# A change to a kernel

A Trainium2 kernel in raw Bass. Each change is traced through the code before it is run; then its result is given, and at the end why.

## The inputs

From the reference program:

~~~python
kernel_name = 'mk_flamingo_gated_d4_seqx_r8_16d327'
~~~

The reference program's inputs, by name, type and shape:

~~~text
x: float32 [4, 512, 128]
ctx_1024: float32 [4, 77, 128]
mask_SxS2_bk0: bool [512, 77]
mask_BxS2_ik0: int32 [4, 77]
mask_BxS2_if1: int32 [4, 77]
g_xattn: float32 [4]
g_ffn: float32 [4]
L0_xattn_Wq: float32 [128, 128]
L0_xattn_bq: float32 [128]
L0_xattn_Wk: float32 [128, 128]
L0_xattn_bk: float32 [128]
L0_xattn_Wv: float32 [128, 128]
L0_xattn_bv: float32 [128]
L0_xattn_Wo: float32 [128, 128]
L0_xattn_bo: float32 [128]
L0_ffn_Win: float32 [128, 64]
L0_ffn_bin_: float32 [64]
L0_ffn_W1: float32 [64, 16]
L0_ffn_b1: float32 [64, 16]
L0_ffn_W2: float32 [64, 16]
L0_ffn_b2: float32 [64]
L0_ffn_Wout: float32 [64, 128]
L0_ffn_bout: float32 [128]
L1_xattn_Wq: float32 [128, 128]
L1_xattn_bq: float32 [128]
L1_xattn_Wk: float32 [128, 128]
L1_xattn_bk: float32 [128]
L1_xattn_Wv: float32 [128, 128]
L1_xattn_bv: float32 [128]
L1_xattn_Wo: float32 [128, 128]
L1_xattn_bo: float32 [128]
L1_xattn_w1: float32 [64, 3]
L1_xattn_b1: float32 [64]
L1_xattn_w2: float32 [64, 64]
L1_xattn_b2: float32 [64]
L1_xattn_w3: float32 [1, 64]
L1_xattn_b3: float32 [1]
L1_ffn_router_w: float32 [128, 4]
L1_ffn_router_b: float32 [4]
L1_ffn_w1: float32 [4, 128, 512]
L1_ffn_w3: float32 [4, 128, 512]
L1_ffn_w2: float32 [4, 512, 128]
L2_xattn_Wq: float32 [128, 128]
L2_xattn_bq: float32 [128]
L2_xattn_Wk: float32 [128, 128]
L2_xattn_bk: float32 [128]
L2_xattn_Wv: float32 [128, 128]
L2_xattn_bv: float32 [128]
L2_xattn_Wo: float32 [128, 128]
L2_xattn_bo: float32 [128]
L2_ffn_gate_w: float32 [8, 128]
L2_ffn_rms_w: float32 [128]
L2_ffn_W1: float32 [8, 352, 128]
L2_ffn_W2: float32 [8, 352, 128]
L2_ffn_W3: float32 [8, 128, 352]
L3_xattn_W: float32 [128, 128]
L3_xattn_diagonal: float32 [128]
L3_ffn_W_experts: float32 [8, 128, 128]
L3_ffn_b_experts: float32 [8, 128]
L3_ffn_W_router: float32 [8, 128]
L3_ffn_b_router: float32 [8]
~~~

## The kernel

This version passes the check below. Parts that the changes do not touch are left out, as marked.

~~~python
import math
from contextlib import ExitStack
import concourse.bass as bass
from concourse import mybir
F32 = mybir.dt.float32
F32R = mybir.dt.float32r
BF16 = mybir.dt.bfloat16
ALU = mybir.AluOpType
ACT = mybir.ActivationFunctionType
AX = mybir.AxisListType
P = 128
T = 4
N = P * T
B = 4
STREAMS = 2
S2 = 77
H = 16
HD = 8
G = 4
J = H // G
ROOT = float(HD) ** -0.5
OFF = float(2.0 ** 100)
PAD = -3.0e38
# ... lines 24 to 33 left out
EMAX = 8
QK = 96
LG = 16
# ... lines 37 to 46 left out
    def up(self, *key, by=1):
        self.total += by
        self.counts[key] = self.total
        return (self.sem, by)
    def at(self, *key):
        return (self.sem, self.seen[key] if self.seen else 1)
def build(nc, a, out, seen, counts):
    with ExitStack() as ctx:
        sems = []
        def sb(name, shape, dt=F32):
            return ctx.enter_context(nc.sbuf_tensor(name, shape, dt))
# ... lines 58 to 61 left out
        bank = [ctx.enter_context(nc.psum_tensor(f"bank{i}", [P, 512], F32)) for i in range(8)]
        ident = sb("ident", [P, P])
# ... lines 64 to 68 left out
        ones = sb("ones", [P, P])
# ... lines 70 to 78 left out
        bcol = sb("bcol", [P, 3, 2, G])
# ... lines 80 to 96 left out
        m1_w2 = sb("m1_w2", [P, MOE1, F1 // P, P])
        m2_router = sb("m2_router", [P, MOE2])
        m2_rms = sb("m2_rms", [P, 1])
        m2_w1 = sb("m2_w1", [P, MOE2 * F2])
        m2_w2 = sb("m2_w2", [P, MOE2 * F2])
        m2_w3 = sb("m2_w3", [P, MOE2, 3, P])
        m3_router = sb("m3_router", [P, MOE3])
        m3_rb = sb("m3_rb", [1, MOE3])
        m3_w = sb("m3_w", [P, MOE3, P])
# ... lines 106 to 111 stand in the diff
            nat1 = [tmp(f"nat1{i}", [P, P]) for i in range(3)]
            Wq = [tmp(f"Wq{l}", [P, P]) for l in range(3)]
            Wk = [tmp(f"Wk{l}", [P, P]) for l in range(3)]
            nat_in = tmp("nat_in", [P, M0])
            natwo = tmp("natwo", [P, P])
            brow = tmp("brow", [1, 2, 3, P])
            nat3x = tmp("nat3x", [P, P])
            nat_t1 = tmp("nat_t1", [64, 3])
            nat_t2 = tmp("nat_t2", [64, 64])
# ... lines 121 to 135 left out
            zeroed = sig("zeroed")
# ... lines 137 to 230 left out
            def _(pool):
                pool.memset(ident[:], 0.0)
                pool.memset(ones[:], 1.0)
                pool.memset(quad[:], 1.0)
                pool.memset(minus_half[:], -0.5)
                pool.memset(onesb[:], 1.0).then_inc(*zeroed.up("all"))
                pool.wait_ge(*zeroed.at("all"))
                pool.affine_select(out=ident[:], in_=ident[:], compare_op=ALU.not_equal, fill=1.0, base=0,
                                   pattern=[[-1, P]], channel_multiplier=1).then_inc(*const.up("ident"))
                pool.affine_select(out=quad_b[:], in_=quad[:], compare_op=ALU.is_ge, fill=0.0, base=0,
                                   pattern=[[-32, 4], [-HD, J]], channel_multiplier=1).then_inc(*const.up("quad_low"))
# ... lines 242 to 247 stand in the diff
                dve.wait_ge(*landed["mask"].at("all"))
                dve.tensor_copy(mf[:], m8[:]).then_inc(*folded.up("mask8"))
                dve.wait_ge(*folded.at("mask8"))
                dve.tensor_scalar(mf[:], mf[:], -1.0, OFF, ALU.add, ALU.mult).then_inc(*folded.up("mask"))
                dve.wait_ge(*folded.at("mask"))
                dve.tensor_copy(mask_q[:], mf[:])
                dve.wait_ge(*landed["turn"].at("all"))
                dve.tensor_tensor(nat_f0[:, 3, :].rearrange("c (m i) -> c m i", i=I0),
                                  nat_f0[:, 0, :].rearrange("c (m i) -> c m i", i=I0),
                                  nat_bin[:].unsqueeze(2).to_broadcast([C0, M0 // C0, I0]), ALU.mult) \
                    .then_inc(*folded.up("binw"))
                dve.wait_ge(*folded.at("binw"))
                dve.tensor_tensor(nat_f0[:, 3, :], nat_f0[:, 3, :], nat_f0[:, 1, :], ALU.add).then_inc(*folded.up("b1"))
                dve.wait_ge(*const.at("ident"))
                dve.tensor_copy(identb[:], ident[:])
                for pick, e in ((pick1, MOE1), (pick2, MOE2)):
                    dve.tensor_tensor(pick[:], ident[0:2 * e, 0:e], ident[0:2 * e, e:2 * e], ALU.add)
                dve.wait_ge(*const.at("quad"))
                dve.tensor_reduce(hmask[:], quad[:].rearrange("p q j -> p j q"), AX.X, ALU.add)
# ... lines 267 to 275 left out
                for l in range(3):
                    for wide, w in ((WqR, Wq), (WkR, Wk)):
                        dve.tensor_copy(wide[l][:].rearrange("p g (q c) -> p g q c", c=32),
                                        w[l][:].rearrange("p (g c) -> p g c", c=32).unsqueeze(2).to_broadcast([P, G, 4, 32]))
                dve.tensor_copy(f0_in[:].rearrange("p (m i) -> p m i", i=I0), nat_in[:].unsqueeze(2).to_broadcast([P, M0, I0]))
                for c in range(C0):
                    dve.tensor_scalar(f0_out[:, c, :], f0_out[:, c, :], f0_cols[:, 2, c:c + 1], None, ALU.mult)
                dve.wait_ge(*turned.at("columns"))
                dve.tensor_copy(bcol[:], bank[0][:, 0:24].rearrange("p (l i g) -> p l i g", l=3, i=2))
                dve.tensor_tensor(f0_bias[:], bank[0][:, 24:25], f0_bout[:], ALU.add)
                for f, s in enumerate((ROOT / (N * S2), -ROOT / N, 1.0 / (N * (S2 - 1)))):
                    dve.tensor_scalar(t_w1b[:, f, :], bank[1][:, f * 64:(f + 1) * 64], s, None, ALU.mult)
            @block.tensor
            def _(pe):
                pe.wait_ge(*const.at("ident"))
                for i, (load, row) in enumerate(groups):
# ... lines 292 to 298 left out
                    for src, dst, at in row:
                        k, m = src.shape
                        op = pe.transpose(bank[i % 8][0:m, at:at + k], src, ident[0:k, 0:k])
                    op.then_inc(*turned.up(i))
                last = len(groups) - 1
                for i in range(max(0, last - 7), last + 1):
                    pe.wait_ge(*(keptA if i % 2 else keptD).at(i))
                pe.wait_ge(*landed["small"].at("all"))
                for l in range(3):
                    for i in range(2):
                        for g in range(G):
                            c = (l * 2 + i) * G + g
                            for q in range(4):
                                pe.matmul(bank[0][32 * q:32 * q + 32, c:c + 1], brow[0:1, i, l, 32 * g:32 * g + 32],
                                          ones[0:1, 0:1], start=True, stop=True, tile_position=(0, 32 * q))
                pe.matmul(bank[0][:, 24:25], f0_wout[:], f0_b2[:], start=True, stop=True)
                for f in range(3):
                    op = pe.matmul(bank[1][:, f * 64:(f + 1) * 64], ident[0:3, f:f + 1].to_broadcast([3, P]), t_w1T[:], start=True, stop=True)
                op.then_inc(*turned.up("columns"))
        main(nc, a, out, dict(locals()))
def main(nc, a, out, v):
    ctx, sb, sig, bank = v["ctx"], v["sb"], v["sig"], v["bank"]
    ident, identb = v["ident"], v["identb"]
    quad, hmask, ones, onesb, minus_half, gates_col = (v[n] for n in (
        "quad", "hmask", "ones", "onesb", "minus_half", "gates_col"))
    WqR, WkR, Wv, Wo, rows, bcol, W3x, diag = (v[n] for n in ("WqR", "WkR", "Wv", "Wo", "rows", "bcol", "W3x", "diag"))
    t_w1b, t_b1, t_b2, t_w2T, t_w3, t_b3 = (v[n] for n in ("t_w1b", "t_b1", "t_b2", "t_w2T", "t_w3", "t_b3"))
    f0_in, f0_out, f0_cols, f0_bias = (v[n] for n in ("f0_in", "f0_out", "f0_cols", "f0_bias"))
# ... lines 327 to 332 stand in the diff
    def two(name, shape, dt=F32):
        return [sb(f"{name}{s}", shape, dt) for s in range(STREAMS)]
    x = two("x", [P, T, P])
    ctxn = two("ctxn", [S2, P])
    ctxT = two("ctxT", [P, S2])
    xf = two("xf", [P, N])
# ... lines 339 to 347 stand in the diff
    mr_i = two("mr_i", [1, 2, S2], mybir.dt.int32)
    mk = two("mk", [S2, 4])
# ... lines 350 to 356 stand in the diff
    gp = two("gp", [P, T, 2 * EMAX])
    gs = two("gs", [P, 2, T])
    gT = two("gT", [2 * EMAX, N], F32R)
    x2r = two("x2r", [P, 2, S2])
    nm3 = two("nm3", [P, T])
    nmT3 = two("nmT3", [1, N])
    xn = sb("xn", [P, T, P])
    Ksp = sb("Ksp", [P, G, S2])
    qsum = sb("qsum", [P, G])
# ... lines 366 to 368 left out
    x1r = [Os[:, s, :] for s in range(STREAMS)]
    rden = sb("rden", [P, G, T, J])
    att = sb("att", [P, T, P])
    attT = sb("attT", [P, N])
    oT = sb("oT", [P, N])
    hb = [sb(f"hb{i}", [P, N]) for i in range(3)]
    xw = [sb(f"xw{i}", [P, N]) for i in range(2)]
    Eb = sb("Eb", [P, 2, J * S2])
    Eq = sb("Eq", [P, 2, J * S2])
# ... lines 378 to 393 stand in the diff
    to_clear = range(mine[0], mine[1] + 1)
    xv = a["x"].rearrange("(i s) (p t) d -> i s p t d", s=STREAMS, t=T)
    ov = out.rearrange("(i s) (p t) d -> i s p t d", s=STREAMS, t=T)
    cv = a["ctx_1024"].rearrange("(i s) k d -> i s k d", s=STREAMS)
    ik = a["mask_BxS2_ik0"].rearrange("(i s) k -> i s k", s=STREAMS)
    jf = a["mask_BxS2_if1"].rearrange("(i s) k -> i s k", s=STREAMS)
    MHA = ("A0", "A1", "A2")
    NS = T * G
    chunks = {"F1": [(e, i, o, m) for e in range(MOE1) for i, (o, m) in enumerate(pieces(F1))],
              "F2": [(e, i, o, m) for e in range(MOE2) for i, (o, m) in enumerate(pieces(F2))]}
    Q0 = 5
    S0 = Q0 + G
    S1 = S0 + NS
    RING = (1, 0, 4)
    def steps_pre(k):
        if k in MHA:
            return S1 + (13 if k == "A1" else 3)
        return 5 if k == "F0" else 11
    def steps_main(k):
        return {"A": H + 4, "F": 0}[k[0]] if k in MHA else {"A3": 3, "F0": C0 + 4, "F3": MOE3 + 3}.get(k) or len(chunks[k]) + 3
# ... lines 414 to 427 left out
    it = ctx.enter_context(nc.Fori(0, B // STREAMS))
    with nc.Block() as block:
        @block.sync
        def _(sp):
            for s in range(STREAMS):
# ... lines 433 to 437 left out
            for s in range(STREAMS):
                sp.wait_ge(*done_x.at(UNITS - STREAMS + s))
                sp.dma_start(ov[it, s], x[s][:]).then_inc(*stored.up(s, by=16))
            sp.wait_ge(*stored.at(STREAMS - 1))
        @block.gpsimd
        def _(pool):
            def pre(u):
                s, k = u % STREAMS, kind(u)
                pool.wait_ge(*mv_s.at(u))
                pool.tensor_scalar_add(rstd[s][:, 0, :], mv[s][:, :, 1], LN_EPS).then_inc(*rs_s.up(u, "eps"))
                pool.wait_ge(*rs_s.at(u, "eps"))
                pool.tensor_tensor(rstd[s][:, 1, :], rstd[s][:, 0, :], minus_half[:], ALU.pow).then_inc(*rs_s.up(u))
                if k == "F2":
                    pool.wait_ge(*rs_s.at(u))
                    pool.tensor_tensor(rstd[s][:, 2, :], rstd[s][:, 1, :], rstd[s][:, 1, :], ALU.mult).then_inc(*rs_s.up(u, "sq"))
                    pool.wait_ge(*rs_s.at(u, "sq"))
                    pool.tensor_tensor(rstd[s][:, 2, :], rstd[s][:, 2, :], mv[s][:, :, 1], ALU.mult).then_inc(*rs_s.up(u, "ms"))
                    pool.wait_ge(*rs_s.at(u, "ms"))
                    pool.tensor_scalar_add(rstd[s][:, 2, :], rstd[s][:, 2, :], RMS_EPS).then_inc(*rs_s.up(u, "ms_eps"))
                    pool.wait_ge(*rs_s.at(u, "ms_eps"))
                    pool.tensor_tensor(rstd[s][:, 3, :], rstd[s][:, 2, :], minus_half[:], ALU.pow).then_inc(*rs_s.up(u, "rms"))
                for i in range(steps_pre(k)):
                    if k == "A1" and S0 + 3 <= i < S1 + 3:
                        n = i - S0 - 3
                        pool.wait_ge(*eexp.at(u, n))
                        if n >= 2:
                            pool.wait_ge(*temp.at(u, "sums", n - 2))
                        pool.tensor_tensor(Eq[:, n % 2, :], Eb[:, n % 2, :], Eb[:, n % 2, :], ALU.mult).then_inc(*esq.up(u, n))
                    yield
# ... lines 467 to 483 stand in the diff
            def pre(u):
                s, k = u % STREAMS, kind(u)
                l = int(k[1])
                def normalized():
                    act.wait_ge(*xT_ps.at(u, T - 1))
                    act.activation(xf[s][:], bank[4][:], ACT.Copy, scale=m2_rms[:, 0:1] if k == "F2" else 1.0) \
                        .then_inc(*xf_s.up(u))
                for i in range(steps_pre(k)):
                    if k in MHA:
                        if i == 1 and k == "A0":
                            act.wait_ge(*ctx_ps.at(s))
                            act.activation(ctxT[s][:], bank[1][:, 0:S2], ACT.Copy).then_inc(*ctx_t.up(s))
                        if i == 3:
                            if u >= 1 and kind(u - 1) == k:
                                act.wait_ge(*kt_s.at(u - 1, J - 1))
# ... lines 499 to 507 stand in the diff
                        if i == 4:
                            normalized()
                        if Q0 < i <= Q0 + G:
# ... lines 511 to 524 stand in the diff
                                                    accum_out=Z[:, 0, t, g * J + j:g * J + j + 1])
                            op.then_inc(*eexp.up(u, n))
                        if i == S1 + 2:
                            act.wait_ge(*nmps.at(u))
                            for g in range(G):
                                act.activation(Qs[s][QK:QK + H, g, :], bank[4][QK:QK + H, :], ACT.Copy).then_inc(*nmT_s.up(u, g))
                        if i == S1 + 6:
                            act.wait_ge(*tps.at(u, 0))
                            act.activation(hid[:, 0, :], bank[0][0:64, 0:H], ACT.Gelu, bias=t_b1[:, 0:1]).then_inc(*tact.up(u, 0))
                        if i == S1 + 8:
                            act.wait_ge(*tps.at(u, 1))
                            act.activation(hid[:, 1, :], bank[1][0:64, 0:H], ACT.Gelu, bias=t_b2[:, 0:1]).then_inc(*tact.up(u, 1))
                        if i == S1 + 11:
                            act.wait_ge(*temp.at(u, "clip"))
                            act.activation(invt[:, 1, :], invt[:, 0, :], ACT.Exp, scale=-1.0).then_inc(*tact.up(u, 2))
# ... lines 540 to 544 left out
                    elif k == "A3":
                        if i == 6:
                            act.wait_ge(*qps.at(u, 0))
                            act.activation(x1r[s], bank[0][:], ACT.Relu).then_inc(*qhi.up(u, 0))
# ... lines 549 to 551 left out
                    elif k in router:
                        E = router[k][2]
                        if i == 7:
                            act.wait_ge(*less.at(u))
                            act.activation(gw[s][:, :, 0:E], gw[s][:, :, 0:E], ACT.Exp).then_inc(*ge.up(u))
                        if i == 10:
                            act.wait_ge(*gps.at(u))
                            act.activation(gT[s][0:2 * E, :], bank[4][0:2 * E, :], ACT.Copy).then_inc(*gT_s.up(u))
                    yield
            def body(u):
                s, k = u % STREAMS, kind(u)
                l = int(k[1])
                if k in MHA:
# ... lines 565 to 569 left out
                    for h in range(H):
# ... lines 571 to 573 left out
                        if l == 1:
                            act.wait_ge(*temp.at(u, "invt"))
                        act.activation(PT[h % NPT][:], bank[(2, 3, 5)[h % 3]][0:S2, :], ACT.Exp,
                                       scale=invt[:, 2, h:h + 1] if l == 1 else ROOT,
                                       bias=mk[s][:, 2:3] if l == 2 else 0.0).then_inc(*pt.up(u, h))
# ... lines 579 to 589 left out
                if k == "A3":
                    act.wait_ge(*st.at(u, 0))
                    act.activation(PT[0][:], bank[2][0:S2, :], ACT.Exp, bias=mk[s][:, 3:4]).then_inc(*pt.up(u, 0))
# ... lines 593 to 596 left out
                if k == "F0":
                    for c in range(C0):
# ... lines 599 to 601 left out
                        act.activation(hb[c % 3][:], bank[(2, 3, 6)[c % 3]][:], ACT.Relu, scale=f0_cols[:, 0, c:c + 1],
                                       bias=f0_cols[:, 1, c:c + 1]).then_inc(*chkA.up(u, c))
# ... lines 604 to 616 left out
                act.activation(oT[:], bank[5][:], ACT.Identity, bias=f0_bias[:, 0:1] if k == "F0" else 0.0) \
# ... lines 618 to 623 left out
        def _(dve):
            def pre(u):
                s, k = u % STREAMS, kind(u)
                l = int(k[1])
                def statistics():
                    if u < STREAMS:
                        dve.wait_ge(*in_x[s].at("all"))
                    else:
                        dve.wait_ge(*done_x.at(u - STREAMS))
                    for t in range(T):
                        dve.bn_stats(stats[s][:, t, :], x[s][:, t, :]).then_inc(*stat_s.up(u, t))
                    for t in range(T):
                        dve.wait_ge(*stat_s.at(u, t))
                        op = dve.bn_aggr(mv[s][:, t, :], stats[s][:, t, :])
                    op.then_inc(*mv_s.up(u))
                def masks():
                    dve.wait_ge(*in_mask[s].at(1, 1))
                    dve.tensor_copy(mk[s][:, 0:1], mk_i[s][:, 0:1])
                    dve.tensor_copy(mk[s][:, 3:4], mk_i[s][:, 1:2])
                    dve.tensor_copy(mr_f[s][:], mr_i[s][:]).then_inc(*msk.up("raw", s))
                    dve.wait_ge(*msk.at("raw", s))
                    dve.tensor_scalar(mk[s][:, 1:2], mk[s][:, 0:1], 0.0, None, ALU.not_equal)
                    dve.tensor_scalar(mk[s][:, 3:4], mk[s][:, 3:4], -1.0, 1.0e4, ALU.add, ALU.mult)
                    dve.tensor_scalar(mr_f[s][:, 0, :], mr_f[s][:, 0, :], 0.0, None, ALU.not_equal).then_inc(*msk.up("kept", s))
                    dve.wait_ge(*msk.at("kept", s))
# ... lines 649 to 655 stand in the diff
                    dve.wait_ge(*rs_s.at(u))
                    if u >= 1:
                        dve.wait_ge(*xT_ps.at(u - 1, T - 1))
                    for t in range(T):
                        dve.tensor_scalar(xn[:, t, :], x[s][:, t, :], mv[s][:, t, 0:1], rstd[s][:, 1, t:t + 1],
                                          ALU.subtract, ALU.mult).then_inc(*xn_s.up(u, t))
                    if k == "F2":
                        for t in range(T):
                            dve.wait_ge(*xn_s.at(u, t))
                            dve.scalar_tensor_tensor(out=x[s][:, t, :], in0=xn[:, t, :], scalar=gates_col[:, 1, 2:3],
                                                     in1=x[s][:, t, :], op0=ALU.mult, op1=ALU.add).then_inc(*xn_s.up(u, t, "x"))
                        dve.wait_ge(*rs_s.at(u, "rms"))
                        for t in range(T):
                            dve.wait_ge(*xn_s.at(u, t, "x"))
                            dve.tensor_scalar(xn[:, t, :], xn[:, t, :], rstd[s][:, 3, t:t + 1], None, ALU.mult) \
# ... lines 671 to 677 stand in the diff
                    for t in range(T):
                        dve.max(top[s][:, t, :], lg[s][:, t, :]).then_inc(*lg_s.up(u, "top", t))
                    dve.wait_ge(*lg_s.at(u, "top", T - 1))
                    dve.tensor_tensor(gw[s][:, :, 0:E], lg[s][:, :, 0:E], top[s][:, :, 0:1].to_broadcast([P, T, E]),
                                      ALU.subtract).then_inc(*less.up(u))
                    dve.memset(top[s][:, :, 2:8], PAD).then_inc(*lg_s.up(u, "two"))
                    dve.wait_ge(*lg_s.at(u, "two"))
                    for t in range(T):
                        dve.match_replace(rep[s][:, t, :], in_to_replace=top[s][:, t, :], in_values=lg[s][:, t, :],
                                          imm_value=-PAD).then_inc(*lg_s.up(u, "rep", t))
                    dve.wait_ge(*lg_s.at(u, "rep", T - 1))
                    dve.tensor_tensor(rep[s][:, :, 0:E], rep[s][:, :, 0:E], lg[s][:, :, 0:E], ALU.not_equal) \
                        .then_inc(*lg_s.up(u, "sel"))
                def weigh_experts(E):
                    dve.wait_ge(*ge.at(u))
                    dve.wait_ge(*lg_s.at(u, "sel"))
                    if k == "F3":
                        dve.tensor_reduce(gs[s][:, 0, :], gw[s][:, :, 0:E], AX.X, ALU.add).then_inc(*lg_s.up(u, "sum"))
                        dve.wait_ge(*lg_s.at(u, "sum"))
                    dve.tensor_tensor(gw[s][:, :, 0:E], gw[s][:, :, 0:E], rep[s][:, :, 0:E], ALU.mult) \
                        .then_inc(*lg_s.up(u, "kept"))
                    dve.wait_ge(*lg_s.at(u, "kept"))
                    if k != "F3":
                        dve.tensor_reduce(gs[s][:, 0, :], gw[s][:, :, 0:E], AX.X, ALU.add).then_inc(*lg_s.up(u, "sum"))
# ... lines 702 to 704 left out
                    dve.tensor_tensor(gw[s][:, :, 0:E], gw[s][:, :, 0:E],
                                      gs[s][:, 1, :].unsqueeze(2).to_broadcast([P, T, E]), ALU.mult) \
                        .then_inc(*lg_s.up(u, "whole"))
                    dve.wait_ge(*lg_s.at(u, "whole"))
                    dve.tensor_copy(gp[s][:, :, 0:E].bitcast(F32R), gw[s][:, :, 0:E]).then_inc(*lg_s.up(u, "high"))
                    dve.wait_ge(*lg_s.at(u, "high"))
                    dve.tensor_tensor(gp[s][:, :, E:2 * E], gw[s][:, :, 0:E], gp[s][:, :, 0:E], ALU.subtract) \
                        .then_inc(*lg_s.up(u, "gates"))
                for i in range(steps_pre(k)):
# ... lines 714 to 719 left out
                    if k in MHA:
                        if i == 4:
                            dve.wait_ge(*ksp.at(u, G - 1))
                            for g in range(G):
                                dve.scalar_tensor_tensor(out=Ksp[32:64, g, :], in0=bank[0][32:64, g * S2:(g + 1) * S2],
                                                         scalar=bcol[32:64, l, 1, g:g + 1], in1=Ksp[32:64, g, :],
                                                         op0=ALU.add, op1=ALU.subtract).then_inc(*klo.up(u, g))
                        if i == 5:
                            dve.wait_ge(*klo.at(u, G - 1))
                            ktv = KT[s][0:QK].rearrange("p (g j) k -> p g j k", j=J)
                            for j in range(J):
                                dve.tensor_scalar(ktv[:, :, j, :], Ksp[0:QK], hmask[0:QK, j:j + 1], None, ALU.mult) \
                                    .then_inc(*kt_s.up(u, j))
                        if Q0 + 2 <= i < Q0 + 2 + G:
                            g = i - Q0 - 2
                            dve.wait_ge(*qhi.at(u, g))
                            dve.scalar_tensor_tensor(out=Qs[s][64:QK, g, :], in0=bank[RING[g % 3]][64:QK, :],
                                                     scalar=bcol[64:QK, l, 0, g:g + 1], in1=Qs[s][64:QK, g, :].bitcast(F32),
                                                     op0=ALU.add, op1=ALU.subtract).then_inc(*qlo.up(u, g))
                        if S0 < i <= S1:
                            n = i - S0 - 1
                            t, g = n // G, n % G
                            dve.wait_ge(*sps.at(u, n))
# ... lines 743 to 758 stand in the diff
                            dve.tensor_reduce(feat[:, 1, :], nm[s][:].rearrange("p t h -> p h t"), AX.X, ALU.add)
                            dve.tensor_tensor(pk[0:QK], qsum[0:QK], ksum[s][0:QK], ALU.mult).then_inc(*temp.up(u, "pk"))
                            dve.wait_ge(*temp.at(u, "inv"))
                            dve.tensor_tensor(zt[:, 1], Z[:, 1], zt[:, 0], ALU.mult).then_inc(*temp.up(u, "z1"))
                            dve.wait_ge(*temp.at(u, "z1"))
                            dve.tensor_tensor(zt[:, 1], zt[:, 1], zt[:, 0], ALU.mult).then_inc(*temp.up(u, "z2"))
                            dve.wait_ge(*temp.at(u, "z2"))
                            dve.tensor_scalar(zt[:, 1], zt[:, 1], 1.0 / S2, None, ALU.subtract).then_inc(*temp.up(u, "z3"))
                            dve.tensor_tensor(feat[:, 0, :].rearrange("p (g j) -> p g j", j=J),
                                              pk[:].unsqueeze(2).to_broadcast([P, G, J]),
                                              quad[:, 0:1, :].to_broadcast([P, G, J]), ALU.mult)
                            dve.wait_ge(*temp.at(u, "z3"))
                            dve.tensor_reduce(feat[:, 2, :], zt[:, 1].rearrange("p t h -> p h t"), AX.X, ALU.add) \
                                .then_inc(*temp.up(u, "feat"))
                        if i == S1 + 10:
                            dve.wait_ge(*tps.at(u, 2))
                            dve.tensor_scalar(invt[:, 0, :], bank[0][0:S2, 0:H], t_b3[:, 0:1], LOG_T_MIN, ALU.add, ALU.max) \
                                .then_inc(*temp.up(u, "low"))
                            dve.wait_ge(*temp.at(u, "low"))
                            dve.tensor_scalar(invt[:, 0, :], invt[:, 0, :], LOG_T_MAX, None, ALU.min).then_inc(*temp.up(u, "clip"))
                        if i == S1 + 12:
                            dve.wait_ge(*tact.at(u, 2))
                            if u >= 1 and kind(u - 1) == k:
                                dve.wait_ge(*pt.at(u - 1, H - 1))
                            dve.tensor_scalar(invt[:, 2, :], invt[:, 1, :], 0.5, None, ALU.mult).then_inc(*temp.up(u, "invt"))
                    elif k == "A3":
                        if i == 5:
                            dve.wait_ge(*x2_s.at(u))
                            dve.tensor_scalar(x2r[s][:, 1, :], x2r[s][:, 0, :], diag[:, 0:1], None, ALU.mult).then_inc(*qlo.up(u, 1))
                        if i == 8:
                            dve.wait_ge(*sps.at(u, 0))
                            dve.tensor_reduce(nm3[s][:], bank[1][:, 0:T * S2].rearrange("p (t k) -> p t k", k=S2), AX.X, ALU.max,
                                              negate=True).then_inc(*nm_s.up(u, 0))
                    elif k in router:
                        E = router[k][2]
                        if i == 6:
                            two_largest(E)
                        if i == 8:
                            weigh_experts(E)
                    yield
            def body(u):
                s, k = u % STREAMS, kind(u)
                l = int(k[1])
                gate = gates_col[:, 0 if k[0] == "A" else 1, l:l + 1]
                def residual(src, after):
                    dve.wait_ge(*after.at(u))
                    dve.scalar_tensor_tensor(out=x[s][:].rearrange("p t d -> p (t d)"), in0=src[:], scalar=gate,
                                             in1=x[s][:].rearrange("p t d -> p (t d)"), op0=ALU.mult, op1=ALU.add) \
                        .then_inc(*done_x.up(u))
                if k in MHA:
                    def divide(g):
# ... lines 810 to 813 left out
                        dve.reciprocal(rden[:, g], turned[:, :, :, HD]).then_inc(*norm.up(u, g, "inv"))
                        dve.wait_ge(*norm.at(u, g, "inv"))
                        dve.tensor_tensor(att[:, :, 32 * g:32 * g + 32].rearrange("p t (j d) -> p t j d", d=HD),
                                          turned[:, :, :, 0:HD], rden[:, g].unsqueeze(3).to_broadcast([P, T, J, HD]),
                                          ALU.mult).then_inc(*norm.up(u, g))
# ... lines 819 to 829 left out
                if k == "A3":
# ... lines 831 to 834 left out
                    dve.tensor_scalar(gs[s][:, 1, :], gs[s][:, 0, :], gate, None, ALU.mult).then_inc(*x3_s.up(u, "gate"))
# ... lines 836 to 841 left out
                    op.then_inc(*done_x.up(u))
# ... lines 843 to 847 left out
                if k in chunks:
                    def share(e):
                        dve.wait_ge(*wbps.at(u, e))
                        dve.tensor_tensor(xw[e % 2][:], xf[s][:], bank[7][:], ALU.mult).then_inc(*xw_s.up(u, e))
                    share(0)
                    for n, (e, i, o, m) in enumerate(chunks[k]):
                        dve.wait_ge(*chkA.at(u, n))
                        dve.wait_ge(*chk.at(u, n))
                        dve.tensor_tensor(hb[n % 3][0:m, :], hb[n % 3][0:m, :], bank[(2, 3, 6)[(2 * n + 1) % 3]][0:m, :],
                                          ALU.mult).then_inc(*chkV.up(u, n))
# ... lines 858 to 860 left out
                if k == "F3":
                    for e in range(MOE3):
# ... lines 863 to 865 left out
                        dve.tensor_tensor(xw[e % 2][:], xf[s][:], bank[(2, 7)[e % 2]][:], ALU.mult).then_inc(*xw_s.up(u, e))
# ... lines 867 to 873 left out
        def _(pe):
            reader = {}
# ... lines 876 to 879 left out
            def pre(u):
                s, k = u % STREAMS, kind(u)
                l = int(k[1])
                def transpose_x():
                    free(4)
                    for t in range(T):
                        pe.wait_ge(*(xn_s.at(u, t, "y") if k == "F2" else xn_s.at(u, t)))
                        pe.transpose(bank[4][:, t * P:(t + 1) * P], xn[:, t, :], ident[:]).then_inc(*xT_ps.up(u, t))
                    reader[4] = (xf_s, u)
                for i in range(steps_pre(k)):
                    if k in MHA:
                        if i == 0 and k == "A0":
                            pe.wait_ge(*in_ctx[s].at("all"))
                            free(1)
                            pe.transpose(bank[1][:, 0:S2], ctxn[s][:], ident[0:S2, 0:S2]).then_inc(*ctx_ps.up(s))
                            reader[1] = (ctx_t, s)
                        if i == 2:
                            free(0)
                            pe.wait_ge(*ctx_t.at(s))
                            for g in range(G):
                                op = pe.matmul(bank[0][:, g * S2:(g + 1) * S2], WkR[l][:, g, :], ctxT[s][:], start=True, stop=True)
                            op.then_inc(*kps.up(u))
                            reader[0] = (klo, u, G - 1)
                            free(1)
                            pe.matmul(bank[1][0:S2, 0:P], ctxT[s][:], Wv[l][:], start=True, stop=False)
                            pe.matmul(bank[1][0:S2, 0:P], ones[0:1, 0:S2], rows[0:1, 0, l, :], start=False, stop=True) \
                                .then_inc(*vps.up(u))
                            reader[1] = (vp_s, u)
                        if i == 3:
                            transpose_x()
                        if Q0 <= i < S0:
                            g = i - Q0
                            b = RING[g % 3]
                            pe.wait_ge(*xf_s.at(u))
                            free(b)
                            pe.matmul(bank[b][:], WqR[l][:, g, :], xf[s][:], start=True, stop=True).then_inc(*qps.up(u, g))
                            reader[b] = (qlo, u, g)
                        if S0 <= i < S1:
                            n = i - S0
                            t, g = n // G, n % G
                            b = RING[(G + n) % 3]
                            free(b)
                            if n == 0:
                                pe.wait_ge(*kt_s.at(u, J - 1))
# ... lines 924 to 926 left out
                            op = pe.matmul(dst, Qs[s][0:QK, g, t * P:(t + 1) * P],
                                           KT[s][0:QK, J * g:J * g + J, :].rearrange("p h k -> p (h k)"),
                                           start=True, stop=l == 1)
                            if l == 0:
                                op = pe.matmul(dst, identb[:], mask_q[:, t:t + 1, :].to_broadcast([P, J, S2]),
                                               start=False, stop=True)
                            if l == 2:
                                pe.wait_ge(*msk.at("all", s))
# ... lines 935 to 941 stand in the diff
                            for t in range(T):
                                op = pe.matmul(bank[4][QK:QK + H, t * P:(t + 1) * P], nm[s][:, t, :], ident[:],
                                               start=True, stop=True, tile_position=(0, QK))
                            op.then_inc(*nmps.up(u))
                            reader[4] = (nmT_s, u, G - 1)
                        if i == S1 + 5:
                            free(0)
                            pe.wait_ge(*temp.at(u, "feat"))
                            for f in range(3):
                                op = pe.matmul(bank[0][0:64, 0:H], t_w1b[:, f, :], feat[:, f, :], start=f == 0, stop=f == 2)
                            op.then_inc(*tps.up(u, 0))
                        if i == S1 + 7:
                            free(1)
                            pe.wait_ge(*tact.at(u, 0))
                            pe.matmul(bank[1][0:64, 0:H], t_w2T[:], hid[:, 0, :], start=True, stop=True).then_inc(*tps.up(u, 1))
                        if i == S1 + 9:
                            pe.wait_ge(*tact.at(u, 1))
                            pe.matmul(bank[0][0:S2, 0:H], t_w3[:, 0:1].to_broadcast([64, S2]), hid[:, 1, :],
                                      start=True, stop=True).then_inc(*tps.up(u, 2))
                            reader[0] = (temp, u, "low")
                            reader[1] = (tact, u, 1)
                    elif i == 3:
                        transpose_x()
                        if k == "A3":
                            free(1)
                            pe.matmul(bank[1][:, 0:S2], W3x[:], ctxT[s][:], start=True, stop=True).then_inc(*qps.up(u, 1))
                            reader[1] = (x2_s, u)
                    elif k == "A3":
                        if i == 5:
                            free(0)
                            pe.wait_ge(*xf_s.at(u))
                            pe.matmul(bank[0][:], W3x[:], xf[s][:], start=True, stop=True).then_inc(*qps.up(u, 0))
                            reader[0] = (qhi, u, 0)
                        if i == 7:
                            free(1)
                            pe.wait_ge(*qlo.at(u, 1))
                            pe.wait_ge(*qhi.at(u, 0))
# ... lines 979 to 983 left out
                            reader[1] = (nm_s, u, 0)
                        if i == 9:
                            free(4)
                            pe.wait_ge(*nm_s.at(u, 0))
# ... lines 988 to 990 left out
                            reader[4] = (nmT_s, u)
                    elif k in router:
                        w, b, E = router[k]
                        if i == 5:
                            free(0)
                            pe.wait_ge(*xf_s.at(u))
                            for t in range(T):
                                dst = bank[0][:, t * E:(t + 1) * E]
                                op = pe.matmul(dst, xf[s][:, t * P:(t + 1) * P], w[:], start=True, stop=b is None)
                                if b is not None:
                                    op = pe.matmul(dst, ones[0:1, 0:P], b[:], start=False, stop=True)
                            op.then_inc(*lps.up(u))
                            reader[0] = (lg_s, u, "logits")
                        if i == 9:
                            free(4)
                            pe.wait_ge(*lg_s.at(u, "gates"))
                            for t in range(T):
                                op = pe.transpose(bank[4][0:2 * E, t * P:(t + 1) * P], gp[s][:, t, 0:2 * E], ident[:])
                            op.then_inc(*gps.up(u))
                            reader[4] = (gT_s, u)
                    yield
            def body(u):
                s, k = u % STREAMS, kind(u)
                l = int(k[1])
                if k in MHA:
                    vals = VM[s] if l == 2 else VP[s]
                    def weigh(g):
# ... lines 1018 to 1022 left out
                                           start=True, stop=True, tile_position=(0, 32 * j))
                        op.then_inc(*ops.up(u, g))
                        reader[6 + g % 2] = (os_s, u, g)
                    def turn(g):
                        free(6 + g % 2)
                        for t in range(T):
                            op = pe.transpose(bank[6 + g % 2][:, t * P:(t + 1) * P], Os[:, g % 2, t * P:(t + 1) * P], ident[:])
                        op.then_inc(*tops.up(u, g))
                        reader[6 + g % 2] = (norm, u, g)
# ... lines 1032 to 1039 stand in the diff
                        pe.wait_ge(*nmT_s.at(u, h // J))
                        pe.matmul(dst, KT[s][:, h, :], Qs[s][:, h // J, :], start=l != 0, stop=True).then_inc(*st.up(u, h))
                        reader[b] = (pt, u, h)
                        if h % J == 0 and h:
                            weigh(h // J - 1)
                        if h % J == 2 and h > J:
                            turn(h // J - 1)
                        yield
                    weigh(G - 1)
# ... lines 1049 to 1053 left out
                    for t in range(T):
                        op = pe.transpose(bank[6][:, t * P:(t + 1) * P], att[:, t, :], ident[:])
                    op.then_inc(*aps.up(u))
                    reader[6] = (at_s, u)
# ... lines 1058 to 1060 left out
                    for t in range(T):
                        dst = bank[7][:, t * P:(t + 1) * P]
                        pe.matmul(dst, attT[:, t * P:(t + 1) * P], Wo[l][:], start=True, stop=False)
                        op = pe.matmul(dst, ones[0:1, 0:P], rows[0:1, 1, l, :], start=False, stop=True)
                    op.then_inc(*ft.up(u))
                    reader[7] = (done_x, u)
                    yield
                    return
                if k == "A3":
# ... lines 1070 to 1072 left out
                    pe.matmul(bank[2][0:S2, :], ones[0:1, 0:S2], nmT3[s][:], start=False, stop=True).then_inc(*st.up(u, 0))
                    reader[2] = (pt, u, 0)
# ... lines 1075 to 1078 left out
                    for t in range(T):
                        pe.matmul(bank[6][:, t * P:(t + 1) * P], PT[0][:, t * P:(t + 1) * P], ctxn[s][:], start=True, stop=True)
                        op = pe.matmul(bank[7][:, t:t + 1], PT[0][:, t * P:(t + 1) * P], ones[0:S2, 0:1], start=True, stop=True)
# ... lines 1082 to 1086 left out
                if k == "F0":
# ... lines 1088 to 1093 left out
                    pe.wait_ge(*xf_s.at(u))
# ... lines 1095 to 1105 left out
                if k in chunks:
                    todo = chunks[k]
                    E = router[k][2]
# ... lines 1109 to 1204 left out
~~~

## The check

Each version is built for the chip and then run in the instruction-level simulator with its race detector on. The run must end, and the outputs must be finite and agree with the reference within bounds. A version can fail by a data race, a semaphore race, a deadlock, NaN or inf, wrong values, a read of memory that it has not written, or a refusal by the build. The simulator fills memory that was never written with NaN and refuses most reads of bytes that still belong to an earlier tile.

## Change 1, to the kernel above

~~~diff
--- before.py
+++ after.py
@@ -106,6 +106,11 @@
         m3_b = sb("m3_b", [2 * MOE3, P])
         mask_q = sb("mask_q", [P, T, S2], BF16)
         mask_k = sb("mask_k", [S2, N], BF16)
+        KT = [sb(f"KT{s}", [QK + H, H, S2], F32R) for s in range(STREAMS)]
+        VP = [sb(f"VP{s}", [S2, H, 32]) for s in range(STREAMS)]
+        VM = [sb(f"VM{s}", [S2, H, 32]) for s in range(STREAMS)]
+        lg = [sb(f"lg{s}", [P, T, LG]) for s in range(STREAMS)]
+        pk = sb("pk", [P, G])
         with ExitStack() as pro:
             def tmp(name, shape, dt=F32):
                 return pro.enter_context(nc.sbuf_tensor(name, shape, dt))
@@ -242,6 +247,18 @@
                 pool.wait_ge(*const.at("quad_low"))
                 pool.affine_select(out=quad[:], in_=quad_b[:], compare_op=ALU.is_ge, fill=0.0, base=HD - 1,
                                    pattern=[[32, 4], [HD, J]], channel_multiplier=-1).then_inc(*const.up("quad"))
+                for s in range(STREAMS):
+                    pool.memset(lg[s][:], PAD)
+                    pool.memset(VM[s][:], 0.0)
+                    pool.memset(VP[s][:], 0.0).then_inc(*zeroed.up("values", s))
+                    pool.wait_ge(*zeroed.at("values", s))
+                    pool.memset(VP[s][:, :, HD:HD + 1], 1.0)
+                pool.memset(pk[:], 0.0).then_inc(*zeroed.up("last"))
+                pool.wait_ge(*zeroed.at("last"))
+                for s in range(STREAMS):
+                    pool.tensor_copy(KT[s][QK:QK + H, :, :], ident[QK:QK + H, QK:QK + H].unsqueeze(2).to_broadcast([H, H, S2])) \
+                        .then_inc(*zeroed.up("heads", s))
+                    pool.wait_ge(*zeroed.at("heads", s))
             @block.vector
             def _(dve):
                 dve.wait_ge(*zeroed.at("all"))
@@ -327,6 +344,7 @@
     mask_q, mask_k = v["mask_q"], v["mask_k"]
     router = {"F1": (v["m1_router"], v["m1_rb"], MOE1), "F2": (v["m2_router"], None, MOE2),
               "F3": (v["m3_router"], v["m3_rb"], MOE3)}
+    KT, VP, VM, lg, pk = (v[n] for n in ("KT", "VP", "VM", "lg", "pk"))
     pick = {"F1": v["pick1"], "F2": v["pick2"], "F3": v["pick2"]}
     m1_w1, m1_w3, m1_w2, m2_w1, m2_w2, m2_w3, m2_rms, m3_w, m3_b = (v[n] for n in (
         "m1_w1", "m1_w3", "m1_w2", "m2_w1", "m2_w2", "m2_w3", "m2_rms", "m3_w", "m3_b"))
@@ -339,9 +357,6 @@
     stats = two("stats", [P, T, 6])
     mv = two("mv", [P, T, 2])
     rstd = two("rstd", [P, 4, T])
-    KT = two("KT", [QK + H, H, S2], F32R)
-    VP = two("VP", [S2, H, 32])
-    VM = two("VM", [S2, H, 32])
     Qs = two("Qs", [QK + H, G, N], F32R)
     nm = two("nm", [P, T, H])
     mk_i = two("mk_i", [S2, 2], mybir.dt.int32)
@@ -350,7 +365,6 @@
     mr_f = two("mr_f", [1, 2, S2])
     mr = two("mr", [1, 2, S2], BF16)
     ksum = two("ksum", [P, G])
-    lg = two("lg", [P, T, LG])
     top = two("top", [P, T, 8])
     rep = two("rep", [P, T, LG])
     gw = two("gw", [P, T, EMAX])
@@ -378,16 +392,15 @@
     Z = sb("Z", [P, 2, T, H])
     nms = sb("nms", [P, T, H])
     feat = sb("feat", [P, 3, H])
-    pk = sb("pk", [P, G])
     zt = sb("zt", [P, 2, T, H])
     hid = sb("hid", [64, 2, H])
     invt = sb("invt", [S2, 3, H])
     in_x, in_ctx, in_mask = ([sig(f"{n}{i}") for i in range(STREAMS)] for n in ("in_x", "in_ctx", "in_mask"))
-    (ctx_ps, ctx_t, stat_s, mv_s, rs_s, xn_s, xT_ps, xf_s, done_x, kps, ksp, klo, kt_s, vps, vp_s, zero_s, msk,
+    (ctx_ps, ctx_t, stat_s, mv_s, rs_s, xn_s, xT_ps, xf_s, done_x, kps, ksp, klo, kt_s, vps, vp_s, msk,
      qps, qhi, qlo, sps, nm_s, nmps, nmT_s, esub, eexp, esq, temp, tps, tact, st, pt, ops, os_s, tops, norm, aps,
      at_s, lps, lg_s, less, ge, gps, gT_s, wbps, xw_s, chk, chkA, chkV, fps, oT_s, ft, x2_s, x3_s, stored) = (
         sig(n) for n in (
-            "ctx_ps ctx_t stat_s mv_s rs_s xn_s xT_ps xf_s done_x kps ksp klo kt_s vps vp_s zero_s msk "
+            "ctx_ps ctx_t stat_s mv_s rs_s xn_s xT_ps xf_s done_x kps ksp klo kt_s vps vp_s msk "
             "qps qhi qlo sps nm_s nmps nmT_s esub eexp esq temp tps tact st pt ops os_s tops norm aps "
             "at_s lps lg_s less ge gps gT_s wbps xw_s chk chkA chkV fps oT_s ft x2_s x3_s stored").split())
     mine = sorted(s.num for s in (in_x[0].sem, stored.sem))
@@ -467,17 +480,6 @@
             def body(u):
                 for _ in range(steps_main(kind(u))):
                     yield
-            pool.memset(pk[:], 0.0)
-            for s in range(STREAMS):
-                pool.memset(VP[s][:], 0.0)
-                pool.memset(VM[s][:], 0.0).then_inc(*zero_s.up("values", s))
-                pool.wait_ge(*zero_s.at("values", s))
-                pool.memset(VP[s][:, :, HD:HD + 1], 1.0)
-                pool.memset(lg[s][:], PAD).then_inc(*zero_s.up("ones", s))
-                pool.wait_ge(*zero_s.at("ones", s))
-                pool.tensor_copy(KT[s][QK:QK + H, :, :], ident[QK:QK + H, QK:QK + H].unsqueeze(2).to_broadcast([H, H, S2])) \
-                    .then_inc(*zero_s.up(s))
-                pool.wait_ge(*zero_s.at(s))
             run(pre, body)
         @block.scalar
         def _(act):
@@ -499,9 +501,9 @@
                             act.wait_ge(*kps.at(u))
                             for g in range(G):
                                 act.activation(Ksp[:, g, :].bitcast(F32R), bank[0][:, g * S2:(g + 1) * S2], ACT.Identity,
-                                               bias=bcol[:, l, 1, g:g + 1], accum_out=ksum[s][:, g:g + 1]).then_inc(*ksp.up(u, g))
+                                               bias=bcol[:, l, 1, g:g + 1],
+                                               accum_out=ksum[s][:, g:g + 1] if l == 1 else None).then_inc(*ksp.up(u, g))
                             act.wait_ge(*vps.at(u))
-                            act.wait_ge(*zero_s.at(s))
                             act.activation(VP[s][:, :, 0:HD] if l != 2 else VM[s][:, :, 0:HD],
                                            bank[1][0:S2, 0:P].rearrange("p (h d) -> p h d", d=HD), ACT.Copy,
                                            scale=mk[s][:, 1:2] if l == 2 else 1.0).then_inc(*vp_s.up(u))
@@ -511,14 +513,17 @@
                             g = i - Q0 - 1
                             act.wait_ge(*qps.at(u, g))
                             act.activation(Qs[s][0:QK, g, :], bank[RING[g % 3]][0:QK, :], ACT.Identity, bias=bcol[0:QK, l, 0, g:g + 1],
-                                           accum_out=qsum[0:QK, g:g + 1]).then_inc(*qhi.up(u, g))
+                                           accum_out=qsum[0:QK, g:g + 1] if l == 1 else None).then_inc(*qhi.up(u, g))
                         if l == 1 and S0 + 2 <= i < S1 + 2:
                             n = i - S0 - 2
                             t, g = n // G, n % G
                             act.wait_ge(*esub.at(u, n))
                             if n >= 2:
                                 act.wait_ge(*esq.at(u, n - 2))
-                            for j in range(J):
+                                act.wait_ge(*temp.at(u, "sums", n - 2))
+                            if n % 2:
+                                op = act.activation(Eb[:, 1, :], Eb[:, 1, :], ACT.Exp, scale=ROOT)
+                            for j in range(0 if n % 2 else J):
                                 op = act.activation(Eb[:, n % 2, j * S2:(j + 1) * S2],
                                                     bank[RING[(G + n) % 3]][:, j * S2:(j + 1) * S2], ACT.Exp, scale=ROOT,
                                                     bias=nms[:, t, g * J + j:g * J + j + 1],
@@ -649,7 +654,6 @@
                     dve.tensor_scalar(mk[s][:, 2:3], mk[s][:, 1:2], -1.0, OFF, ALU.add, ALU.mult)
                     dve.tensor_scalar(mr[s][:, 0, :], mr_f[s][:, 0, :], -1.0, OFF, ALU.add, ALU.mult)
                     dve.tensor_scalar(mr[s][:, 1, :], mr_f[s][:, 1, :], -1.0, 1.0e4, ALU.add, ALU.mult)
-                    dve.wait_ge(*zero_s.at(s))
                     dve.tensor_copy(VM[s][:, :, HD:HD + 1], mk[s][:, 1:2].unsqueeze(2).to_broadcast([S2, H, 1])) \
                         .then_inc(*msk.up("all", s))
                 def normalize():
@@ -671,7 +675,8 @@
                                 .then_inc(*xn_s.up(u, t, "y"))
                 def two_largest(E):
                     dve.wait_ge(*lps.at(u))
-                    dve.wait_ge(*zero_s.at(s))
+                    if E < EMAX:
+                        dve.memset(lg[s][:, :, E:EMAX], PAD)
                     dve.tensor_copy(lg[s][:, :, 0:E], bank[0][:, 0:T * E].rearrange("p (t e) -> p t e", e=E)) \
                         .then_inc(*lg_s.up(u, "logits"))
                     dve.wait_ge(*lg_s.at(u, "logits"))
@@ -743,16 +748,30 @@
                             dve.tensor_reduce(nm[s][:, t, J * g:J * g + J],
                                               bank[RING[(G + n) % 3]][:, 0:J * S2].rearrange("p (h k) -> p h k", k=S2),
                                               AX.X, ALU.max, negate=True).then_inc(*nm_s.up(u, n))
-                            if l == 1:
-                                dve.wait_ge(*nm_s.at(u, n))
-                                dve.tensor_scalar(nms[:, t, J * g:J * g + J], nm[s][:, t, J * g:J * g + J], ROOT, None, ALU.mult) \
-                                    .then_inc(*esub.up(u, n))
-                        if l == 1 and S0 + 4 <= i < S1 + 4:
-                            n = i - S0 - 4
+                        if l == 1 and S0 + 3 <= i < S1 + 3:
+                            n = i - S0 - 3
                             t, g = n // G, n % G
+                            if n % 2:
+                                dve.wait_ge(*eexp.at(u, n))
+                                dve.tensor_reduce(Z[:, 0, t, J * g:J * g + J], Eb[:, 1, :].rearrange("p (h k) -> p h k", k=S2),
+                                                  AX.X, ALU.add)
                             dve.wait_ge(*esq.at(u, n))
                             dve.tensor_reduce(Z[:, 1, t, J * g:J * g + J], Eq[:, n % 2, :].rearrange("p (h k) -> p h k", k=S2),
                                               AX.X, ALU.add).then_inc(*temp.up(u, "sums", n))
+                        if l == 1 and S0 < i <= S1:
+                            n = i - S0 - 1
+                            t, g = n // G, n % G
+                            dve.wait_ge(*nm_s.at(u, n))
+                            if n % 2 == 0:
+                                dve.tensor_scalar(nms[:, t, J * g:J * g + J], nm[s][:, t, J * g:J * g + J], ROOT, None, ALU.mult) \
+                                    .then_inc(*esub.up(u, n))
+                            else:
+                                if n >= 2:
+                                    dve.wait_ge(*temp.at(u, "sums", n - 2))
+                                dve.tensor_tensor(Eb[:, 1, :].rearrange("p (h k) -> p h k", k=S2),
+                                                  bank[RING[(G + n) % 3]][:, 0:J * S2].rearrange("p (h k) -> p h k", k=S2),
+                                                  nm[s][:, t, J * g:J * g + J].unsqueeze(2).to_broadcast([P, J, S2]), ALU.add) \
+                                    .then_inc(*esub.up(u, n))
                         if i == S1 + 4:
                             dve.wait_ge(*temp.at(u, "sums", NS - 1))
                             dve.reciprocal(zt[:, 0], Z[:, 0]).then_inc(*temp.up(u, "inv"))
@@ -935,7 +954,7 @@
                                 op = pe.matmul(dst, onesb[:], mr[s][0:1, 0:1, :].to_broadcast([1, J, S2]),
                                                start=False, stop=True)
                             op.then_inc(*sps.up(u, n))
-                            reader[b] = (eexp, u, n) if l == 1 else (nm_s, u, n)
+                            reader[b] = (nm_s, u, n) if l != 1 else (esub, u, n) if n % 2 else (eexp, u, n)
                         if i == S1 + 1:
                             pe.wait_ge(*nm_s.at(u, NS - 1))
                             free(4)
@@ -1032,8 +1051,6 @@
                     for h in range(H):
                         b = (2, 3, 5)[h % 3]
                         free(b)
-                        if h == 0:
-                            pe.wait_ge(*zero_s.at(s))
                         dst = bank[b][0:S2, :]
                         if l == 0:
                             pe.matmul(dst, identb[0:S2, 0:S2], mask_k[:], start=True, stop=False)
~~~

### Trace

1. The hunks in order.
- `build`: `KT`, `VP`, `VM`, `lg`, `pk` are allocated before the prologue's temporaries.
- Pool prologue: memsets of `lg`, `VM`, `VP`, `pk`, the ones column of `VP`, and the head rows of `KT`, on new keys of `zeroed`.
- `main`: the five names come from `v`; the old allocations and `zero_s` go; Pool's fill inside the loop goes.
- Scalar: `accum_out` on `ksum` and `qsum` only for `l == 1`; no `zero_s` wait; odd tiles of A1 take one in-place Exp on `Eb[:, 1, :]`; a new wait on `temp` "sums".
- Vector: two `zero_s` waits go; `lg[..., E:EMAX]` gets a memset; A1's sums move one step earlier; odd tiles write `Eb[:, 1, :]` from PSUM and reduce `Z[:, 0]`.
- PE: `reader[b]` is split by parity; one `zero_s` wait goes.

2. Space. The early allocations per partition are `KT` 2·16·77·4 = 9856 bytes, `VP` and `VM` 4·16·32·4 = 8192, `lg` 512, `pk` 16: 18576 bytes more under the prologue's temporaries. The total of `main` does not grow. The prologue peak cannot be formed, as many temporaries are left out. The visible ones are small: `nat1`, `Wq`, `Wk` take 4608 bytes together. The temporaries are released before `main` allocates two `Qs` of 8192 bytes each, two `x`, two `xf`, `hb` and more. Nothing printed points to an overflow.

3. Prologue fill. Does Pool read `ident` too early? The `ident` select is `const` 1, `quad_low` is 2, and Pool has passed `pool.wait_ge(*const.at("quad_low"))`, so `ident` is complete. `zeroed` counts 1 for "all", 2 and 3 for the values of each stream, 4 for "last", 5 and 6 for heads, all raised by Pool. The Vector wait for 1 stays true at later totals, and only "all" can be the first increment.

4. The ones column follows `pool.wait_ge(*zeroed.at("values", s))`. Could the whole-tile memset of `VP` land after it? That memset carries the increment, so no. The Trainium skill warns that Pool cores are not mutually ordered between instructions; here both writes address the same partitions, and a wait stands between them anyway. The unsignalled `VM` and `lg` memsets precede it on a FIFO engine. The `KT` copy reads `ident` rows 96 to 103, already covered in step 3. Pool waits for heads 1 before leaving its prologue program, so the writes are complete there. The handoff to the main block is the one that `ident`, `hmask` and `bcol` also need; its details are not printed.

5. Does one fill survive both trips of `Fori(0, 2)`? `KT` rows 96 to 103: Vector writes only `KT[s][0:QK]`. `VP`: Scalar writes columns 0:8, so column 8 stays 1 and 9 to 31 stay 0. `VM`: columns 0:8 by Scalar, column 8 by `masks()`, the rest 0. `pk`: only `pk[0:QK]` is written, so rows 96 to 127 remain 0 for `feat`. `lg`: columns 8 to 15 are never written later. Columns E to 7 can hold logits of a wider router from an earlier unit or trip; the new `dve.memset(lg[s][:, :, E:EMAX], PAD)` resets them before `dve.max`. With E = 8 all eight columns are overwritten by the copy. The memset and the copy touch disjoint columns, and the copy's "logits" increment follows the memset on Vector's FIFO. This closes the persistence question.

6. `ksum` and `qsum`. Their printed reader is the `pk` product under A1. For A0 and A2 no sum is produced and none is read. For `l == 1` each column g = 0..3 is still written before `pk`, with the same signals `ksp` and `qhi`.

7. A1, first tiles, with S0 = 9, S1 = 25. Tile n is scored at step 9+n in bank `RING[(4+n)%3]`: n=0 bank 0, n=1 bank 4, n=2 bank 1, n=3 bank 0. At step 10 Vector reduces `nm` for tile 0, then writes `nms`, `esub` 0. At step 11 Scalar takes four Exps of tile 0 with `accum_out`, while Vector reduces tile 1 and writes `Eb[:, 1, :]` = score + negated max, `esub` 1. At step 12 Scalar runs Exp with scale ROOT in place on slot 1. Algebra: ROOT·(s − max) equals the even form ROOT·s + `nms`. `nm` is read after `dve.wait_ge(*nm_s.at(u, n))`. The Vector add has one PSUM input and one SBUF input, which the Trainium skill's PSUM page allows. Odd `nms` stay unwritten, and the only printed use is the even bias.

8. Does slot 1 get overwritten early at n = 3? At step 13 Vector first does the sums of tile 1: it waits `eexp` 1, reduces `Z[:, 0]`, waits `esq` 1, reduces `Eq`, raises "sums" 1. Only then does it wait `temp.at(u, "sums", 1)` and write slot 1. Scalar's write and Pool's read of tile 1 have both ended. For n = 1 of the next A1 unit, the former unit waited for `"sums", NS - 1` at S1+4, so slot 1 is free.

9. Is there a cycle through the new Scalar wait? Scalar tile n waits `esub` n, `esq` n−2, "sums" n−2. Vector's order is nm n, sums n−2, esub n. Sums n−2 need `esq` n−2, hence `eexp` n−2, hence `esub` n−2 and sums n−4, all earlier on Vector. Take n = 8 at Vector step 18: sums 6 need Scalar tile 6 of step 17, which needs sums 4 of Vector step 16. nm 8 needs score 8, which needs the bank of tile 5, released by `esub` 5. Nothing points forward. Pool at step 18 squares tile 6 after sums 4.

10. Banks. Even tile: Vector's reduce ends before `esub`, Scalar reads next, and `eexp` releases the bank. Odd tile: both readers are on Vector and `esub` ends the second; Scalar reads only SBUF. Tile 3 reuses tile 0's bank after `eexp` 0; tile 4 (bank 4) reuses tile 1's after `esub` 1. At the end tile 13 has bank 4, 14 bank 1, 15 bank 0. `free(4)` at S1+1 sees `esub` 13, and `free(0)` at S1+5 sees `esub` 15. No bank is released with a reader left.

11. Last sums: n = 15 falls at step S0+18 = S1+2, inside `i < S1 + 3`. The reciprocal at S1+4 waits "sums" 15. Even `Z[:, 0, ...]` entries come from Scalar before `eexp`, which Pool's `esq` and so Vector's sums follow; odd ones come from Vector before the signalled reduce. All 64 columns are written. Every printed `temp` increment is Vector's, so the new order of keys remains monotone.

12. `op` for odd n is bound by the single activation and the inner `range(0)` leaves it, so `eexp` rises once. The names list and the tuple both lose `zero_s`, so they stay aligned, and every shown wait on it is gone: Pool's own in its fill, Scalar's value write, `masks`, `two_largest`, PE at h = 0.

13. Weighing: no fault stands. The riskiest access is Vector's write of `Eb[:, 1, :]` for odd n, closed by `dve.wait_ge(*temp.at(u, "sums", n - 2))` after the `eexp` and `esq` waits. The remaining doubt is the prologue's peak space and the unprinted block handoff. The forecast is a pass.

Verdict before the run: it passes the check (chance of passing: 88 in 100).

### Result

The version passed the check.

## Why change 1 passed

A near version produced NaN or inf:

~~~text
NonfiniteError: gs0 has 76 nonfinite elements, 3.7109375%
~~~

From that version to this one:

~~~diff
--- before.py
+++ after.py
@@ -676,4 +676,6 @@
                 def two_largest(E):
                     dve.wait_ge(*lps.at(u))
+                    if E < EMAX:
+                        dve.memset(lg[s][:, :, E:EMAX], PAD)
                     dve.tensor_copy(lg[s][:, :, 0:E], bank[0][:, 0:T * E].rearrange("p (t e) -> p t e", e=E)) \
                         .then_inc(*lg_s.up(u, "logits"))
~~~

The change moves the `PAD` fill of `lg` from a block that Pool ran on every trip of `Fori` to the prologue, which runs once. `dve.max` reads all 16 columns of `lg`, while the copy writes only `0:E`. On the second trip a narrow router therefore meets a wider router's logits in columns `E` to 7.

The line that keeps it right is `dve.memset(lg[s][:, :, E:EMAX], PAD)` under `if E < EMAX`. It and the copy write disjoint columns on Vector's FIFO, ahead of the "logits" wait.

The near version lacks only those two lines. There, stale logits can take both places in `top`. `match_replace` then changes no column in `0:E`, so `rep` becomes zero there, and the sum of the kept weights in `gs` is zero. A reciprocal of it, likely in the left-out lines before "whole", gives inf, which fits "gs0 has 76 nonfinite elements". A stale maximum can also drive the `Exp` terms towards zero.

The lines that set `MOE1`, `MOE2` and `MOE3` are left out. That F1 is the narrow router is likely, since the old fill came once per trip and passed. The rule comes from the code: a fill done once holds only for bytes that no later unit overwrites.

On a chip. No chip run of this version is shown, and a pass in the simulator leaves that open.

The trace in hindsight. The forecast was right. Step 5 decided it: it named the stale columns `E` to 7 "from an earlier unit or trip" and quoted the memset that resets them. One number in it is false: steps 4 and 5 give the head rows of `ident` and `KT` as 96 to 103, but with `QK = 96` and `H = 16` the slice `QK:QK + H` is rows 96 to 111. Both arguments hold for those rows as well, since the `ident` select is complete and Vector writes only `KT[s][0:QK]`. Recounted: 18576 bytes of early buffers, `zeroed` totals 1 to 6, tile 15 in bank 0, last sums at step 27. Step 13 ranked the `Eb[:, 1, :]` write as the riskiest; the near run shows that the `lg` columns were a real break point, and no run tests that `Eb` wait. Steps 2 and 4 left the prologue space and the block handoff to left-out lines; the pass settles both for the checker.

To carry over. When a per-trip fill is hoisted out of a loop, list for each buffer the columns that later units write and the wider range that is read. Any column written by one user and only read by a narrower one that relies on the fill value needs a reset between that write and that read.
